# A change to a kernel

A Trainium2 kernel in raw Bass. Each change is traced through the code before it is run; then its result is given, and at the end why.

## The inputs

From the reference program:

~~~python
kernel_name = 'mk_flamingo_gated_d1_seqx_r4_7771a1'
~~~

The reference program's inputs, by name, type and shape:

~~~text
x: float32 [4, 1024, 256]
ctx_1024: float32 [4, 154, 256]
g_xattn: float32 [1]
g_ffn: float32 [1]
L0_xattn_Wq: float32 [256, 256]
L0_xattn_bq: float32 [256]
L0_xattn_Wk: float32 [256, 256]
L0_xattn_bk: float32 [256]
L0_xattn_Wv: float32 [256, 256]
L0_xattn_bv: float32 [256]
L0_xattn_Wo: float32 [256, 256]
L0_xattn_bo: float32 [256]
L0_ffn_w_fc: float32 [1024, 256]
L0_ffn_b_fc: float32 [1024]
L0_ffn_w_proj: float32 [256, 1024]
L0_ffn_b_proj: float32 [256]
~~~

## The kernel

This version passes the check below. Parts that the changes do not touch are left out, as marked.

~~~python
from contextlib import ExitStack
import concourse.bass as bass
from concourse import mybir
ALU = mybir.AluOpType
ACT = mybir.ActivationFunctionType
AX = mybir.AxisListType
F32 = mybir.dt.float32
BF16 = mybir.dt.bfloat16
I32 = mybir.dt.int32
P = 128
EXPONENT = 0x7F800000
TINY = 2.0 ** -126
ROUND_F32 = 1.5 * 2.0 ** 20
MASKED = -1.0e11
EPS = 1e-5
def build(nc, x, ctx_in, g_xattn, g_ffn, Wq, bq, Wk, bk, Wv, bv, Wo, bo, w_fc, b_fc, w_proj, b_proj, out):
    B, S, D = x.shape
    CTX = ctx_in.shape[1]
    HID = w_fc.shape[0]
    BLK = 32
    HEADS, DH = 16, 16
    KC = D // P
    XB, HB = D // BLK, HID // BLK
    HC = HID // P
    T = S // P
    GT = 4
    NG = T // GT
# ... lines 28 to 36 left out
    UNITS = [(rb, list(range(HG))) for rb in range(RB - 1)] + [(RB - 1, [0, 1]), (RB - 1, [2, 3])]
    NU = len(UNITS)
    KEYS = [min(32 * (rb + 1), CTX) for rb, _ in UNITS]
    SCORES = [(rb, par) for rb in range(RB) for par in range(2)]
    NS = len(SCORES)
# ... lines 42 to 44 left out
    with ExitStack() as stack:
        def sb(name, shape, dt=F32):
            return stack.enter_context(nc.sbuf_tensor(name, shape, dt))
        def ps(name, shape, dt=F32):
            return stack.enter_context(nc.psum_tensor(name, shape, dt))
        def sem(name):
            return stack.enter_context(nc.semaphore(name))
        ident_b = sb("ident_b", [P, P], BF16)
        ident_f = sb("ident_f", [P, P])
        fold = sb("fold", [P, 32])
# ... lines 55 to 67 left out
        tanh_g = sb("tanh_g", [P, 2])
# ... lines 69 to 78 left out
        wfcT = sb("wfcT", [P, KC, HID], BF16)
        wprojT = sb("wprojT", [P, HC, D], BF16)
# ... lines 81 to 99 left out
        mask_rden = sb("mask_rden", [P, 4, 4])
        outs = sb("outs", [P, 4, 4, DH])
# ... lines 102 to 108 stand in the diff
        rstd = sb("rstd", [P, GT])
        mr = sb("mr", [P, GT])
        shift = sb("shift", [P, GT])
        xn = sb("xn", [P, GT, D])
        x_amax = sb("x_amax", [P, GT, XB])
        x_exp = sb("x_exp", [P, GT, XB])
        x_magic = sb("x_magic", [P, GT, XB])
        xq = sb("xq", [P, GT, D], BF16)
        xqT = sb("xqT", [P, GT, KC, P], BF16)
        h = sb("h", [P, 4, HID])
        h_amax = sb("h_amax", [P, 2, HB])
        h_exp = sb("h_exp", [P, 2, HB])
        h_magic = sb("h_magic", [P, 2, HB])
        hq = sb("hq", [P, 4, HID], BF16)
        hqT = sb("hqT", [P, 2, HC, P], BF16)
        fc_ps = [ps(f"fc_ps{i}", [P, HALF]) for i in range(2)]
        hT_ps = [ps(f"hT_ps{i}", [P, HC, P], BF16) for i in range(2)]
        y_ps = ps("y_ps", [P, 512])
        xT_ps = ps("xT_ps", [P, GT, KC, P], BF16)
        att_a = ps("att_a", [P, 512])
        att_b = ps("att_b", [P, 512])
        score_ps = [att_a, att_b]
        rows_in, ctx_rows_in = sem("rows_in"), sem("ctx_rows_in")
        weights_in, wfc_in, wproj_in, small_in, bias_in = (
            sem(n) for n in ("weights_in", "wfc_in", "wproj_in", "small_in", "bias_in"))
        x_in = [sem(f"x_in{g}") for g in range(NG)]
        stored = [sem(f"stored{g}") for g in range(NG)]
# ... lines 136 to 139 left out
        w_amax_done, w_exp_done, w_magic_done, w_added, wq_done, wT_tr, wT_sb = (
            sem(n) for n in ("w_amax_done", "w_exp_done", "w_magic_done", "w_added", "wq_done", "wT_tr", "wT_sb"))
# ... lines 142 to 146 left out
        score_mm, max_done, probs_done, pT_tr, pT_sb, pv_mm, rden_done, mrden_done, outs_done, oT_mm, oT_sb = (
# ... lines 148 to 150 left out
        x1_done, bn_done, mv_done, rstd_step, rstd_done, xn_done = (
            sem(n) for n in ("x1_done", "bn_done", "mv_done", "rstd_step", "rstd_done", "xn_done"))
        x_amax_done, x_exp_done, x_magic_done, x_added, xq_done, xT_tr, xT_sb = (
            sem(n) for n in ("x_amax_done", "x_exp_done", "x_magic_done", "x_added", "xq_done", "xT_tr", "xT_sb"))
        fc_mm, gelu_done, h_amax_done, h_exp_done, h_magic_done, h_added, hq_done, hT_tr, hT_sb, y_mm = (
            sem(n) for n in ("fc_mm", "gelu_done", "h_amax_done", "h_exp_done", "h_magic_done", "h_added",
                             "hq_done", "hT_tr", "hT_sb", "y_mm"))
        y_free = sem("y_free")
        x_groups = x.rearrange("b (g n p) d -> (b g) p n d", p=P, g=NG)
        out_groups = out.rearrange("b (g n p) d -> (b g) p n d", p=P, g=NG)
        def group_of(view, b, g):
            return view[bass.ds(NG * b + g, 1), :, :, :].rearrange("o p n d -> (o p) n d")
# ... lines 163 to 166 left out
        def _(sp):
            def load_attention(b, later):
                if later:
                    sp.wait_ge(rowsn_done, b)
                    sp.wait_ge(ctxT_tr, b)
                sp.dma_start(ctx0[:, :], batch_rows(ctx_in, b, 0, P)).then_inc(ctx_rows_in, 16)
                sp.dma_start(ctx1[:, :], batch_rows(ctx_in, b, P, R1)).then_inc(ctx_rows_in, 16)
                sp.dma_start(rows0[:, :], batch_rows(x, b, FIRST, P)).then_inc(rows_in, 16)
# ... lines 175 to 185 stand in the diff
            sp.dma_start(wv_sb[:, :, :], Wv.rearrange("(c p) n -> p c n", p=P)).then_inc(weights_in, 16)
            sp.dma_start(wo_sb[:, :, :], Wo.rearrange("(c p) n -> p c n", p=P)).then_inc(weights_in, 16)
            load_x(0, 0, False)
            sp.dma_start(wproj_raw[:, :, :], w_proj.rearrange("(c p) k -> p c k", p=P)).then_inc(wproj_in, 16)
            load_x(0, 1, False)
# ... lines 191 to 202 stand in the diff
                nc.gpsimd.memset(a[:, :], 0.0).then_inc(zeroed, 1)
            nc.gpsimd.memset(rowsT[:, :, :], 0.0).then_inc(zeroed, 1)
# ... lines 205 to 221 left out
            def att_rstd(b):
                pool.wait_ge(a_mv_done, 2 * b + 2)
                nc.gpsimd.tensor_tensor(a_ve[:, :], a_mv[:, :, 1], eps[:, 0:2], ALU.add).then_inc(a_rstd_step, 1)
# ... lines 225 to 227 left out
                nc.gpsimd.tensor_tensor(a_mr[:, :], a_mv[:, :, 0], a_rstd[:, :], ALU.mult).then_inc(a_rstd_step, 1)
                pool.wait_ge(a_rstd_step, 3 * b + 3)
# ... lines 230 to 245 stand in the diff
                pool.wait_ge(mv_done, n + 1)
                nc.gpsimd.tensor_tensor(ve[:, :], mv[:, :, 1], eps[:, :], ALU.add).then_inc(rstd_step, 1)
# ... lines 248 to 250 left out
                nc.gpsimd.tensor_tensor(mr[:, :], mv[:, :, 0], rstd[:, :], ALU.mult).then_inc(rstd_step, 1)
# ... lines 252 to 261 left out
            pool.wait_ge(bias_split, 3)
            nc.gpsimd.tensor_tensor(bias_rest[:, 1, :], bias_rest[:, 0, :], bias_hi[:, 1, :], ALU.subtract)\
# ... lines 264 to 281 stand in the diff
                else:
                    pe.wait_ge(resa_done, b)
                for c in range(KC):
# ... lines 285 to 295 stand in the diff
                for c in range(KC):
                    for k in range(KC):
# ... lines 298 to 309 stand in the diff
                for k in range(KC):
# ... lines 311 to 316 stand in the diff
                    mean = att_b[64 * (hg % 2):64 * (hg % 2) + 64, hg // 2:hg // 2 + 1]
# ... lines 318 to 323 stand in the diff
                i.then_inc(resm_mm, 1)
            def scores(b, s):
                rb, par = SCORES[s]
                n, keys, bank = NS * b + s, BKEYS[rb], score_ps[par]
# ... lines 328 to 334 left out
                part = slice(64 * par, 64 * par + 64)
# ... lines 336 to 342 left out
            def turn_probs(b, u):
                rb, gs = UNITS[u]
# ... lines 345 to 349 left out
                for i, hg in enumerate(gs):
                    at = prob_at(rb, hg)
# ... lines 352 to 354 left out
                    if keys > P:
                        last = tr(att_a[0:keys - P, (2 + i) * P:(3 + i) * P], probs[:, at + P:at + keys],
                                  ident_f[:, :])
                last.then_inc(pT_tr, 1)
            def weigh_values(b, u):
# ... lines 360 to 367 stand in the diff
                              start=True, stop=(keys <= P))
                    if keys > P:
                        last = mm(att_b[:, i * (VG + 1):(i + 1) * (VG + 1)], probsT[0:keys - P, 2 + i, :],
                                  v1[:, hg, :], start=False, stop=True)
                last.then_inc(pv_mm, 1)
# ... lines 373 to 378 stand in the diff
                              start=True, stop=True)
                last.then_inc(oT_mm, 1)
            def project_attention(b):
                pe.wait_ge(oT_sb, NU * b + NU)
                for t in range(2):
                    first = R1 + P * t
                    for c in range(KC):
                        last = mm(att_a[:, t * D:(t + 1) * D], attT[:, c, first:first + P], wo_sb[:, c, :],
                                  start=(c == 0), stop=(c == KC - 1))
                last.then_inc(resa_mm, 1)
            def turn_x(b, g):
                pe.wait_ge(xq_done, NG * b + g + 1)
                for t in range(GT):
                    for c in range(KC):
                        last = tr(xT_ps[:, t, c, :], xq[:, t, c * P:(c + 1) * P], ident_b[:, :])
                last.then_inc(xT_tr, 1)
            def fc(b, t, first):
                n = T * b + t
                if t % GT == 0:
                    pe.wait_ge(xT_sb, NG * b + t // GT + 1)
                for s in range(2):
                    if not (first and t == 0):
                        pe.wait_ge(gelu_done, 2 * n - 1 + s)
                    cols = slice(s * HALF, (s + 1) * HALF)
                    mm(fc_ps[s][:, :], ones_b[:, :], bias3[:, cols], start=True, stop=False)
                    for c in range(KC):
                        last = mm(fc_ps[s][:, :], xqT[:, t % GT, c, :], wfcT[:, c, cols], start=False,
                                  stop=(c == KC - 1))
                    last.then_inc(fc_mm, 1)
            def turn_h(b, t):
                pe.wait_ge(hq_done, T * b + t + 1)
                for c in range(HC):
                    last = tr(hT_ps[t % 2][:, c, :], hq[:, t % 4, c * P:(c + 1) * P], ident_b[:, :])
                last.then_inc(hT_tr, 1)
            def proj(b, t):
                n = T * b + t
                pe.wait_ge(y_free, n + 1)
                mm(y_ps[:, 0:D], ones_b[:, :], bias3[:, HID:HID + D], start=True, stop=False)
                pe.wait_ge(hT_sb, n + 1)
                for c in range(HC):
# ... lines 419 to 447 stand in the diff
            for k in range(2):
                pe.wait_ge(wq_done, 1)
                for c in range(HC):
                    last = tr(hT_ps[k][:, c, :], hq[:, c // 4, (c % 4) * D + k * P:(c % 4) * D + (k + 1) * P],
                              ident_b[:, :])
                last.then_inc(wT_tr, 1)
            for k in range(2):
                pe.wait_ge(wq_done, 2)
                pe.wait_ge(wT_sb, k + 1)
                for c in range(HC):
                    last = tr(hT_ps[k][:, c, :], hq[:, 2 + k, c * P:(c + 1) * P], ident_b[:, :])
                last.then_inc(wT_tr, 1)
            turn_x(0, 0)
# ... lines 461 to 468 stand in the diff
            body(B - 1, False)
        @block.scalar
        def _(act):
            run = nc.scalar.activation
            def norm_rows(b):
                act.wait_ge(rows_in, 32 * b + 32)
                act.wait_ge(a_rstd_done, b + 1)
                run(rowsn0[:, :], rows0[:, :], ACT.Identity, bias=a_shift[:, 0:1], scale=a_rstd[:, 0:1])
                run(rowsn1[:, :], rows1[:, :], ACT.Identity, bias=a_shift[0:R1, 1:2], scale=a_rstd[0:R1, 1:2])\
                    .then_inc(rowsn_done, 1)
            def copy_ctxT(b):
                act.wait_ge(ctxT_tr, b + 1)
                run(ctxT[:, :, :], att_a[:, 0:KC * CTX], ACT.Copy).then_inc(ctxT_sb, 1)
            def copy_kT(b):
                act.wait_ge(k_mm, b + 1)
                for c in range(KC):
                    last = run(kT[:, c, :], att_a[:, c * CTX:(c + 1) * CTX], ACT.Identity, bias=bk_sb[:, c:c + 1])
                last.then_inc(kT_sb, 1)
            def copy_qT(b):
                act.wait_ge(q_mm, b + 1)
                for c in range(KC):
                    last = run(qT[:, c, :], att_b[:, c * ROWS:(c + 1) * ROWS], ACT.Identity, bias=bq_sb[:, c:c + 1])
                last.then_inc(qT_sb, 1)
# ... lines 492 to 500 left out
            def copy_probsT(b, u):
# ... lines 502 to 508 left out
            def norm_x(b, g):
                act.wait_ge(rstd_done, NG * b + g + 1)
                for t in range(GT):
                    last = run(xn[:, t, :], xt[:, g, t, :], ACT.Identity, bias=shift[:, t:t + 1],
                               scale=rstd[:, t:t + 1])
                last.then_inc(xn_done, 1)
            def copy_xT(b, g):
                act.wait_ge(xT_tr, NG * b + g + 1)
                run(xqT[:, :, :, :], xT_ps[:, :, :, :], ACT.Copy).then_inc(xT_sb, 1)
            def gelu(b, t):
                n = T * b + t
                for s in range(2):
                    act.wait_ge(fc_mm, 2 * n + s + 1)
                    run(h[:, t % 4, s * HALF:(s + 1) * HALF], fc_ps[s][:, :], ACT.Gelu).then_inc(gelu_done, 1)
            def copy_hT(b, t):
# ... lines 524 to 552 stand in the diff
            act.dma_start(bv_rows[:, :], bv[None, :].broadcast_to([P, D])).then_inc(small_in, 16)
            act.dma_start(bo_rows[:, :], bo[None, :].broadcast_to([P, D])).then_inc(small_in, 16)
            act.dma_start(gates[:, 0:1], g_xattn[None, :].broadcast_to([P, 1])).then_inc(small_in, 16)
            act.dma_start(gates[:, 1:2], g_ffn[None, :].broadcast_to([P, 1])).then_inc(small_in, 16)
# ... lines 557 to 570 left out
            for r, (need, part) in enumerate(((1, bias_hi[:, 0, :]), (3, bias_hi[:, 1, :]), (4, bias_rest[:, 1, :]))):
                act.wait_ge(bias_split, need)
                run(bias3[32 * r:32 * r + 1, 0:HID].rearrange("a (w k) -> a w k", k=HB),
                    part[:, 0:HID].rearrange("a (k w) -> a w k", w=BLK), ACT.Copy)
                run(bias3[32 * r:32 * r + 1, HID:HID + D], part[:, HID:HID + D], ACT.Copy).then_inc(bias3_done, 1)
            for k in range(2):
                act.wait_ge(wT_tr, k + 1)
                run(wfcT[:, k, :], hT_ps[k][:, :, :], ACT.Copy).then_inc(wT_sb, 1)
            for k in range(2):
                act.wait_ge(wT_tr, k + 3)
                run(wprojT[:, :, k * P:(k + 1) * P], hT_ps[k][:, :, :], ACT.Copy).then_inc(wT_sb, 1)
            norm_x(0, 0)
            copy_xT(0, 0)
            gelu(0, 0); gelu(0, 1)
            for u in range(NU):
                copy_probsT(0, u)
            with act.Fori(0, B - 1) as b:
# ... lines 588 to 590 left out
        def _(dve):
            tt, ts, red = nc.vector.tensor_tensor, nc.vector.tensor_scalar, nc.vector.tensor_reduce
            def att_stats(b):
                dve.wait_ge(rows_in, 32 * b + 32)
                nc.vector.bn_stats(a_bn[:, 0, :], rows0[:, :]).then_inc(a_bn_done, 1)
                nc.vector.bn_stats(a_bn[0:R1, 1, :], rows1[:, :]).then_inc(a_bn_done, 1)
                dve.drain()
                nc.vector.bn_aggr(a_mv[:, 0, :], a_bn[:, 0, :]).then_inc(a_mv_done, 1)
                nc.vector.bn_aggr(a_mv[0:R1, 1, :], a_bn[0:R1, 1, :]).then_inc(a_mv_done, 1)
            def copy_rowsT(b):
                dve.wait_ge(rowsT_tr, b + 1)
                nc.vector.tensor_copy(rowsT[:, :, 0:CTX],
                                      att_b[:, 0:KC * ROWS].rearrange("p (c r) -> p c r", c=KC)[:, :, 0:CTX])\
                    .then_inc(rowsT_sb, 1)
            def spread_q(b):
                dve.wait_ge(qT_sb, b + 1)
                for c in range(KC):
                    q = qT[:, c, :].rearrange("p (o n r) -> p o n r", o=1, r=32)
                    last = tt(qdiag[:, c, :, :, :].rearrange("p n j r -> p j n r"), q.broadcast_to([P, 4, RB, 32]),
                              query_mask[:, :, None, None].broadcast_to([P, 4, RB, 32]), ALU.mult)
                last.then_inc(q_sb, 1)
            def copy_v(b):
                dve.wait_ge(v_mm, b + 1)
                tt(v0[:, :, 0:VG], att_a[:, 0:D].rearrange("p (g n) -> p g n", g=HG),
                   bv_rows[:, :].rearrange("p (g n) -> p g n", g=HG), ALU.add)
                tt(v1[:, :, 0:VG], att_a[0:R1, D:2 * D].rearrange("p (g n) -> p g n", g=HG),
                   bv_rows[0:R1, :].rearrange("p (g n) -> p g n", g=HG), ALU.add).then_inc(v_sb, 1)
            def spread_mean(b):
                dve.wait_ge(mean_mm, b + 1)
                nc.vector.tensor_copy(attT[:, :, 0:P], att_b[:, 0:KC, None].broadcast_to([P, KC, P]))\
                    .then_inc(mean_sb, 1)
            def mean_residual(b, later):
                dve.wait_ge(resm_mm, b + 1)
                if later:
                    dve.wait_ge(x1_done, NG * b)
                nc.vector.scalar_tensor_tensor(out=res_mean[:, :], in0=att_a[:, 0:D], scalar=tanh_g[:, 0:1],
                                               in1=gated_bo[:, :], op0=ALU.mult, op1=ALU.add).then_inc(resm_done, 1)
            def max_scores(b, s):
                rb, par = SCORES[s]
                keys = BKEYS[rb]
                dve.wait_ge(score_mm, NS * b + s + 1)
                red(neg_max[:, rb, par, :], score_ps[par][:, 0:2 * keys].rearrange("p (g k) -> p g k", k=keys),
                    AX.X, ALU.max, negate=True).then_inc(max_done, 1)
            def weigh_outs(b, u):
# ... lines 635 to 640 left out
                tt(mask_rden[:, 0:gs, :], head_mask[:, None, :].broadcast_to([P, gs, 4]),
                   rden[:, 0:gs, None].broadcast_to([P, gs, 4]), ALU.mult).then_inc(mrden_done, 1)
                dve.wait_ge(mrden_done, n + 1)
                tt(outs[:, 0:gs, :, :], pv[:, :, 0:VG].rearrange("p g (j d) -> p g j d", j=4),
                   mask_rden[:, 0:gs, :, None].broadcast_to([P, gs, 4, DH]), ALU.mult).then_inc(outs_done, 1)
            def copy_oT(b, u):
                rb, gs = UNITS[u]
                w = KEYS[u] - 32 * rb
                dve.wait_ge(oT_mm, NU * b + u + 1)
                c0, c1 = gs[0] // 2, gs[-1] // 2 + 1
                src = att_b[:, 384:448].rearrange("p (c r) -> p c r", c=KC)
                nc.vector.tensor_copy(attT[:, c0:c1, P + 32 * rb:P + 32 * rb + w], src[:, c0:c1, 0:w])\
                    .then_inc(oT_sb, 1)
            def att_residual(b):
                dve.wait_ge(resa_mm, b + 1)
                nc.vector.scalar_tensor_tensor(out=res_att[:, :, :], in0=att_a[:, :].rearrange("p (t d) -> p t d", t=2),
                                               scalar=tanh_g[:, 0:1],
                                               in1=gated_bo[:, None, :].broadcast_to([P, 2, D]),
                                               op0=ALU.mult, op1=ALU.add).then_inc(resa_done, 1)
            def stats_x(b, g):
                n = NG * b + g
                dve.wait_ge(x1_done, n + 1)
                for t in range(GT):
                    nc.vector.bn_stats(bn[:, t, :], xt[:, g, t, :]).then_inc(bn_done, 1)
                dve.drain()
# ... lines 666 to 672 stand in the diff
                    apply_absolute_value=True).then_inc(x_amax_done, 1)
                dve.wait_ge(x_amax_done, n + 1)
                ts(x_exp[:, :, :].bitcast(I32), x_amax[:, :, :].bitcast(I32), EXPONENT, None, ALU.bitwise_and)\
# ... lines 676 to 743 stand in the diff
            dve.wait_ge(mask_step, 1)
            dve.wait_ge(const_done, 5)
            for q in range(4):
                part = slice(32 * q, 32 * q + 32)
# ... lines 748 to 764 left out
            for i, loaded in enumerate(((wfc_in, 64), (wproj_in, 16))):
                dve.wait_ge(*loaded)
                n, k = (HC, XB) if i == 0 else (KC, HB)
                red(w_amax[:, i, :].rearrange("p (c k) -> p c k", k=k), raw[i], AX.X, ALU.max,
                    apply_absolute_value=True).then_inc(w_amax_done, 1)
# ... lines 770 to 773 left out
                ts(w_magic[:, i, :], w_exp[:, i, :], TINY, ROUND_F32, ALU.max, ALU.mult).then_inc(w_magic_done, 1)
                dve.wait_ge(w_magic_done, i + 1)
                magic = w_magic[:, i, :].rearrange("p (c o k) -> p c o k", c=n, o=1).broadcast_to([P, n, BLK, k])
                summed = h[:, 2 * i:2 * i + 2, :].rearrange("p a f -> p (a f)").rearrange("p (c w k) -> p c w k", c=n, k=k)
                quant = hq[:, 2 * i:2 * i + 2, :].rearrange("p a f -> p (a f)").rearrange("p (c w k) -> p c w k", c=n, k=k)
                tt(summed, raw[i].rearrange("p c k w -> p c w k"), magic, ALU.add).then_inc(w_added, 1)
# ... lines 780 to 788 stand in the diff
            body(B - 1, False)
# ... lines 790 to 792 left out
def kernel(**inputs):
# ... lines 794 to 798 left out
    for name in _INS:
        a = np.ascontiguousarray(inputs[name])
        arrays[f"in_{name}"] = a
        args.append(nc.dram_tensor(f"in_{name}", a.shape, mybir.dt.from_np(a.dtype), kind="ExternalInput").ap())
    x = inputs["x"]
    args.append(nc.dram_tensor("out_0", x.shape, mybir.dt.from_np(x.dtype), kind="ExternalOutput").ap())
    build(nc, *args)
    return run_bass_kernel_spmd(nc, [arrays], core_ids=[0]).results[0]["out_0"]
~~~

## The check

Each version is built for the chip and then run in the instruction-level simulator with its race detector on. The run must end, and the outputs must be finite and agree with the reference within bounds. A version can fail by a data race, a semaphore race, a deadlock, NaN or inf, wrong values, a read of memory that it has not written, or a refusal by the build. The simulator fills memory that was never written with NaN and refuses most reads of bytes that still belong to an earlier tile.

## Change 1, to the kernel above

~~~diff
--- before.py
+++ after.py
@@ -102,7 +102,9 @@
         attT = sb("attT", [P, KC, P + ROWS])
         res_mean = sb("res_mean", [P, D])
         res_att = sb("res_att", [P, 2, D])
+        xin = sb("xin", [P, NG, GT, D])
         xt = sb("xt", [P, NG, GT, D])
+        result = sb("result", [P, NG, GT, D])
         bn = sb("bn", [P, GT, 6])
         mv = sb("mv", [P, GT, 2])
         ve = sb("ve", [P, GT])
@@ -175,11 +177,11 @@
                 sp.dma_start(rows1[:, :], batch_rows(x, b, FIRST + P, R1)).then_inc(rows_in, 16)
             def load_x(b, g, later):
                 if later:
-                    sp.wait_ge(stored[g], 16 * b)
-                sp.dma_start(xt[:, g, :, :], group_of(x_groups, b, g)).then_inc(x_in[g], 16)
+                    sp.wait_ge(x1_done, NG * (b - 1) + g + 1)
+                sp.dma_start(xin[:, g, :, :], group_of(x_groups, b, g)).then_inc(x_in[g], 16)
             def store(b, g):
                 sp.wait_ge(y_free, 1 + T * b + GT * (g + 1))
-                sp.dma_start(group_of(out_groups, b, g), xt[:, g, :, :]).then_inc(stored[g], 16)
+                sp.dma_start(group_of(out_groups, b, g), result[:, g, :, :]).then_inc(stored[g], 16)
             load_attention(0, False)
             sp.dma_start(wk_sb[:, :, :], Wk.rearrange("(c p) n -> p c n", p=P)).then_inc(weights_in, 16)
             sp.dma_start(wq_sb[:, :, :], Wq.rearrange("(c p) n -> p c n", p=P)).then_inc(weights_in, 16)
@@ -191,12 +193,13 @@
             with sp.Fori(0, B - 1) as b:
                 load_attention(b + 1, True)
                 for g in range(NG):
+                    load_x(b + 1, g, True)
+                for g in range(NG):
                     store(b, g)
-                    load_x(b + 1, g, True)
             for g in range(NG):
                 store(B - 1, g)
             for g in range(NG):
-                sp.wait_ge(stored[g], 16 * B)
+                sp.wait_ge(stored[g], 16 * B + 16)
         @block.gpsimd
         def _(pool):
             for a in (ident_b, ident_f, first_causal, bias3):
@@ -230,16 +233,18 @@
                 nc.gpsimd.tensor_tensor(a_shift[:, :], a_mr[:, :], minus_one[:, 0:2], ALU.mult).then_inc(a_rstd_done, 1)
             def add_residual(b, g):
                 pool.wait_ge(x_in[g], 16 * b + 16)
+                if not (isinstance(b, int) and b == 0):
+                    pool.wait_ge(y_free, T * (b - 1) + GT * (g + 1) + 1)
                 if g == 0:
                     pool.wait_ge(resm_done, b + 1)
-                    nc.gpsimd.tensor_tensor(xt[:, g, :, :], xt[:, g, :, :],
+                    nc.gpsimd.tensor_tensor(xt[:, g, :, :], xin[:, g, :, :],
                                             res_mean[:, None, :].broadcast_to([P, GT, D]), ALU.add)\
                         .then_inc(x1_done, 1)
                 else:
-                    nc.gpsimd.tensor_tensor(xt[:, g, 0:2, :], xt[:, g, 0:2, :],
+                    nc.gpsimd.tensor_tensor(xt[:, g, 0:2, :], xin[:, g, 0:2, :],
                                             res_mean[:, None, :].broadcast_to([P, 2, D]), ALU.add)
                     pool.wait_ge(resa_done, b + 1)
-                    nc.gpsimd.tensor_tensor(xt[:, g, 2:4, :], xt[:, g, 2:4, :], res_att[:, :, :], ALU.add)\
+                    nc.gpsimd.tensor_tensor(xt[:, g, 2:4, :], xin[:, g, 2:4, :], res_att[:, :, :], ALU.add)\
                         .then_inc(x1_done, 1)
             def ffn_rstd(b, g):
                 n = NG * b + g
@@ -264,18 +269,18 @@
                 .then_inc(bias_split, 1)
             add_residual(0, 0)
             ffn_rstd(0, 0)
+            add_residual(0, 1)
             with pool.Fori(0, B - 1) as b:
-                add_residual(b, 1)
+                att_rstd(b + 1)
                 ffn_rstd(b, 1)
-                att_rstd(b + 1)
                 add_residual(b + 1, 0)
                 ffn_rstd(b + 1, 0)
-            add_residual(B - 1, 1)
+                add_residual(b + 1, 1)
             ffn_rstd(B - 1, 1)
         @block.tensor
         def _(pe):
             mm, tr = nc.tensor.matmul, nc.tensor.transpose
-            def att_project(b):
+            def turn_ctx(b):
                 pe.wait_ge(ctx_rows_in, 32 * b + 32)
                 if isinstance(b, int) and b == 0:
                     pe.wait_ge(const_done, 2)
@@ -285,11 +290,13 @@
                     tr(att_a[:, c * CTX:c * CTX + P], ctx0[:, c * P:(c + 1) * P], ident_f[:, :])
                     i = tr(att_a[:, c * CTX + P:(c + 1) * CTX], ctx1[:, c * P:(c + 1) * P], ident_f[0:R1, 0:R1])
                 i.then_inc(ctxT_tr, 1)
+            def turn_rows(b):
                 pe.wait_ge(rowsn_done, b + 1)
                 for c in range(KC):
                     tr(att_b[:, c * ROWS:c * ROWS + P], rowsn0[:, c * P:(c + 1) * P], ident_f[:, :])
                     i = tr(att_b[:, c * ROWS + P:c * ROWS + CTX], rowsn1[:, c * P:(c + 1) * P], ident_f[0:R1, 0:R1])
                 i.then_inc(rowsT_tr, 1)
+            def project_k(b):
                 pe.wait_ge(ctxT_sb, b + 1)
                 if isinstance(b, int) and b == 0:
                     pe.wait_ge(weights_in, 64)
@@ -298,12 +305,14 @@
                         i = mm(att_a[:, c * CTX:(c + 1) * CTX], wk_sb[:, k, c * P:(c + 1) * P], ctxT[:, k, :],
                                start=(k == 0), stop=(k == KC - 1))
                 i.then_inc(k_mm, 1)
+            def project_q(b):
                 pe.wait_ge(rowsT_sb, b + 1)
                 for c in range(KC):
                     for k in range(KC):
                         i = mm(att_b[:, c * ROWS:(c + 1) * ROWS], wq_sb[:, k, c * P:(c + 1) * P], rowsT[:, k, :],
                                start=(k == 0), stop=(k == KC - 1))
                 i.then_inc(q_mm, 1)
+            def project_v(b):
                 pe.wait_ge(kT_sb, b + 1)
                 for k in range(KC):
                     mm(att_a[:, 0:D], ctxT[:, k, 0:P], wv_sb[:, k, :], start=(k == 0), stop=(k == KC - 1))
@@ -311,6 +320,7 @@
                     i = mm(att_a[0:R1, D:2 * D], ctxT[:, k, P:CTX], wv_sb[:, k, :], start=(k == 0),
                            stop=(k == KC - 1))
                 i.then_inc(v_mm, 1)
+            def mean_values(b):
                 pe.wait_ge(qT_sb, b + 1)
                 pe.wait_ge(v_sb, b + 1)
                 for hg in range(HG):
@@ -318,6 +328,7 @@
                     mm(mean, v0[:, hg, 0:VG], inv_ctx[:, :], start=True, stop=False)
                     i = mm(mean, v1[:, hg, 0:VG], inv_ctx[0:R1, :], start=False, stop=True)
                 i.then_inc(mean_mm, 1)
+            def project_mean(b):
                 pe.wait_ge(mean_sb, b + 1)
                 for c in range(KC):
                     i = mm(att_a[:, 0:D], attT[:, c, 0:P], wo_sb[:, c, :], start=(c == 0), stop=(c == KC - 1))
@@ -360,8 +371,6 @@
                 rb, gs = UNITS[u]
                 n, keys = NU * b + u, KEYS[u]
                 pe.wait_ge(pT_sb, n + 1)
-                if u >= 1:
-                    pe.wait_ge(oT_sb, n)
                 for i, hg in enumerate(gs):
                     k = min(keys, P)
                     last = mm(att_b[:, i * (VG + 1):(i + 1) * (VG + 1)], probsT[0:k, i, :], v0[0:k, hg, :],
@@ -373,6 +382,8 @@
             def turn_outs(b, u):
                 rb, gs = UNITS[u]
                 pe.wait_ge(outs_done, NU * b + u + 1)
+                if u >= 1:
+                    pe.wait_ge(oT_sb, NU * b + u)
                 for i, hg in enumerate(gs):
                     part = slice(64 * (hg % 2), 64 * (hg % 2) + 64)
                     last = mm(att_b[part, 384 + 32 * (hg // 2):416 + 32 * (hg // 2)], outs[:, i, :, :], fold[:, :],
@@ -419,29 +430,62 @@
                     last = mm(y_ps[:, 0:D], hqT[:, t % 2, c, :], wprojT[:, c, :], start=False, stop=(c == HC - 1))
                 last.then_inc(y_mm, 1)
             def body(b, more):
-                fc(b, 2, False); fc(b, 3, False)
-                turn_h(b, 0); turn_h(b, 1); proj(b, 0); proj(b, 1)
-                turn_x(b, 1)
-                if more:
-                    att_project(b + 1)
-                fc(b, 4, False); fc(b, 5, False)
-                if more:
-                    for s in range(NS):
-                        scores(b + 1, s)
-                turn_h(b, 2); turn_h(b, 3); proj(b, 2); proj(b, 3)
-                fc(b, 6, False); fc(b, 7, False)
-                if more:
-                    for u in range(3):
-                        turn_probs(b + 1, u); weigh_values(b + 1, u); turn_outs(b + 1, u)
-                turn_h(b, 4); turn_h(b, 5); proj(b, 4); proj(b, 5)
-                if more:
-                    turn_x(b + 1, 0)
-                    fc(b + 1, 0, False); fc(b + 1, 1, False)
-                    for u in range(3, NU):
-                        turn_probs(b + 1, u); weigh_values(b + 1, u); turn_outs(b + 1, u)
-                    project_attention(b + 1)
-                turn_h(b, 6); turn_h(b, 7); proj(b, 6); proj(b, 7)
-            att_project(0)
+                for k in range(T):
+                    turn_h(b, k)
+                    if k == 0 and more:
+                        turn_ctx(b + 1)
+                    if k == 1 and more:
+                        project_q(b + 1)
+                    if k == 3 and more:
+                        scores(b + 1, 0); scores(b + 1, 1)
+                    if k == 4 and more:
+                        scores(b + 1, 4); scores(b + 1, 5)
+                    if k == 5 and more:
+                        turn_probs(b + 1, 0)
+                    if k == 6 and more:
+                        weigh_values(b + 1, 1); turn_probs(b + 1, 2)
+                    if k == 7 and more:
+                        turn_outs(b + 1, 3); weigh_values(b + 1, 4); turn_probs(b + 1, 5)
+                    if k + 2 < T:
+                        fc(b, k + 2, False)
+                    elif more:
+                        fc(b + 1, k + 2 - T, False)
+                    if k == 0 and more:
+                        project_k(b + 1)
+                    if k == 1 and more:
+                        project_v(b + 1)
+                    if k == 2 and more:
+                        mean_values(b + 1)
+                    if k == 3 and more:
+                        scores(b + 1, 2)
+                    if k == 4 and more:
+                        scores(b + 1, 6); scores(b + 1, 7)
+                    if k == 5 and more:
+                        weigh_values(b + 1, 0); turn_probs(b + 1, 1)
+                    if k == 6 and more:
+                        turn_outs(b + 1, 1); weigh_values(b + 1, 2); turn_probs(b + 1, 3)
+                    if k == 7 and more:
+                        turn_outs(b + 1, 4); weigh_values(b + 1, 5)
+                    proj(b, k)
+                    if k == 0 and more:
+                        turn_rows(b + 1)
+                    if k == 1:
+                        turn_x(b, 1)
+                    if k == 2 and more:
+                        project_mean(b + 1)
+                    if k == 3 and more:
+                        scores(b + 1, 3)
+                    if k == 4 and more:
+                        scores(b + 1, 8); scores(b + 1, 9)
+                    if k == 5 and more:
+                        turn_x(b + 1, 0)
+                        turn_outs(b + 1, 0)
+                    if k == 6 and more:
+                        turn_outs(b + 1, 2); weigh_values(b + 1, 3); turn_probs(b + 1, 4)
+                    if k == 7 and more:
+                        turn_outs(b + 1, 5)
+                        project_attention(b + 1)
+            turn_ctx(0); turn_rows(0); project_k(0); project_q(0); project_v(0); mean_values(0); project_mean(0)
             pe.wait_ge(masks_done, 1)
             for s in range(NS):
                 scores(0, s)
@@ -461,8 +505,12 @@
             pe.wait_ge(bias3_done, 3)
             pe.wait_ge(wT_sb, 4)
             fc(0, 0, True); fc(0, 1, True)
+            turn_probs(0, 0)
             for u in range(NU):
-                turn_probs(0, u); weigh_values(0, u); turn_outs(0, u)
+                weigh_values(0, u)
+                if u + 1 < NU:
+                    turn_probs(0, u + 1)
+                turn_outs(0, u)
             project_attention(0)
             with pe.Fori(0, B - 1) as b:
                 body(b, True)
@@ -524,29 +572,42 @@
                 act.wait_ge(hT_tr, T * b + t + 1)
                 run(hqT[:, t % 2, :, :], hT_ps[t % 2][:, :, :], ACT.Copy).then_inc(hT_sb, 1)
             def body(b, more):
-                gelu(b, 2); gelu(b, 3)
-                copy_hT(b, 0); copy_hT(b, 1)
-                norm_x(b, 1)
-                copy_xT(b, 1)
-                if more:
-                    norm_rows(b + 1); copy_ctxT(b + 1); copy_kT(b + 1); copy_qT(b + 1)
-                gelu(b, 4); gelu(b, 5)
-                if more:
-                    for s in range(NS):
-                        exp_scores(b + 1, s)
-                copy_hT(b, 2); copy_hT(b, 3)
-                gelu(b, 6); gelu(b, 7)
-                if more:
-                    for u in range(3):
-                        copy_probsT(b + 1, u)
-                copy_hT(b, 4); copy_hT(b, 5)
-                if more:
-                    norm_x(b + 1, 0)
-                    copy_xT(b + 1, 0)
-                    gelu(b + 1, 0); gelu(b + 1, 1)
-                    for u in range(3, NU):
-                        copy_probsT(b + 1, u)
-                copy_hT(b, 6); copy_hT(b, 7)
+                for k in range(T):
+                    if k == 1:
+                        norm_x(b, 1)
+                    if k == 5 and more:
+                        norm_x(b + 1, 0)
+                    if k == 4 and more:
+                        exp_scores(b + 1, 4); exp_scores(b + 1, 5)
+                    copy_hT(b, k)
+                    if k == 0 and more:
+                        copy_ctxT(b + 1)
+                    if k == 1 and more:
+                        copy_qT(b + 1)
+                    if k == 4 and more:
+                        exp_scores(b + 1, 6); exp_scores(b + 1, 7); exp_scores(b + 1, 8); exp_scores(b + 1, 9)
+                    if k == 5 and more:
+                        copy_probsT(b + 1, 0)
+                    if k == 6 and more:
+                        copy_probsT(b + 1, 2)
+                    if k == 7 and more:
+                        copy_probsT(b + 1, 5)
+                    if k + 2 < T:
+                        gelu(b, k + 2)
+                    elif more:
+                        gelu(b + 1, k + 2 - T)
+                    if k == 0 and more:
+                        norm_rows(b + 1); copy_kT(b + 1)
+                    if k == 1:
+                        copy_xT(b, 1)
+                    if k == 3 and more:
+                        for s in range(4):
+                            exp_scores(b + 1, s)
+                    if k == 5 and more:
+                        copy_probsT(b + 1, 1)
+                        copy_xT(b + 1, 0)
+                    if k == 6 and more:
+                        copy_probsT(b + 1, 3); copy_probsT(b + 1, 4)
             as_cols = "(c p) -> p c"
             act.dma_start(bk_sb[:, :], bk.rearrange(as_cols, p=P), allow_slow_non_contiguous=True).then_inc(small_in, 16)
             act.dma_start(bq_sb[:, :], bq.rearrange(as_cols, p=P), allow_slow_non_contiguous=True).then_inc(small_in, 16)
@@ -666,7 +727,7 @@
                 for t in range(GT):
                     last = nc.vector.bn_aggr(mv[:, t, :], bn[:, t, :])
                 last.then_inc(mv_done, 1)
-            def quant_x(b, g):
+            def quant_x_scale(b, g):
                 n = NG * b + g
                 dve.wait_ge(xn_done, n + 1)
                 red(x_amax[:, :, :], xn[:, :, :].rearrange("p t (k w) -> p t k w", w=BLK), AX.X, ALU.max,
@@ -676,68 +737,124 @@
                     .then_inc(x_exp_done, 1)
                 dve.wait_ge(x_exp_done, n + 1)
                 ts(x_magic[:, :, :], x_exp[:, :, :], TINY, ROUND_F32, ALU.max, ALU.mult).then_inc(x_magic_done, 1)
+            def quant_x_add(b, g):
+                n = NG * b + g
                 dve.wait_ge(x_magic_done, n + 1)
                 magic = x_magic[:, :, None, :].broadcast_to([P, GT, BLK, XB])
-                xqv = xq[:, :, :].rearrange("p t (w k) -> p t w k", k=XB)
                 xnv = xn[:, :, :].rearrange("p t (k w) -> p t w k", w=BLK)
                 tt(xnv, xnv, magic, ALU.add).then_inc(x_added, 1)
+            def quant_x_subtract(b, g):
+                n = NG * b + g
                 dve.wait_ge(x_added, n + 1)
-                tt(xqv, xnv, magic, ALU.subtract).then_inc(xq_done, 1)
-            def quant_h(b, j):
-                for t in (2 * j, 2 * j + 1):
-                    dve.wait_ge(gelu_done, 2 * (T * b + t) + 2)
-                    red(h_amax[:, t % 2, :], h[:, t % 4, :].rearrange("p (w k) -> p k w", k=HB), AX.X, ALU.max,
-                        apply_absolute_value=True).then_inc(h_amax_done, 1)
-                n = T // 2 * b + j
-                dve.wait_ge(h_amax_done, 2 * n + 2)
-                ts(h_exp[:, :, :].bitcast(I32), h_amax[:, :, :].bitcast(I32), EXPONENT, None, ALU.bitwise_and)\
+                magic = x_magic[:, :, None, :].broadcast_to([P, GT, BLK, XB])
+                tt(xq[:, :, :].rearrange("p t (w k) -> p t w k", k=XB),
+                   xn[:, :, :].rearrange("p t (k w) -> p t w k", w=BLK), magic, ALU.subtract).then_inc(xq_done, 1)
+            def quant_h_max(b, t):
+                n = T * b + t
+                dve.wait_ge(gelu_done, 2 * n + 2)
+                red(h_amax[:, t % 2, :], h[:, t % 4, :].rearrange("p (w k) -> p k w", k=HB), AX.X, ALU.max,
+                    apply_absolute_value=True).then_inc(h_amax_done, 1)
+            def quant_h_scale(b, t):
+                n = T * b + t
+                dve.wait_ge(h_amax_done, n + 1)
+                ts(h_exp[:, t % 2, :].bitcast(I32), h_amax[:, t % 2, :].bitcast(I32), EXPONENT, None, ALU.bitwise_and)\
                     .then_inc(h_exp_done, 1)
                 dve.wait_ge(h_exp_done, n + 1)
-                ts(h_magic[:, :, :], h_exp[:, :, :], TINY, ROUND_F32, ALU.max, ALU.mult).then_inc(h_magic_done, 1)
+                ts(h_magic[:, t % 2, :], h_exp[:, t % 2, :], TINY, ROUND_F32, ALU.max, ALU.mult)\
+                    .then_inc(h_magic_done, 1)
+            def quant_h_add(b, t):
+                n = T * b + t
                 dve.wait_ge(h_magic_done, n + 1)
-                views = []
-                for t in (2 * j, 2 * j + 1):
-                    hv = h[:, t % 4, :].rearrange("p (w k) -> p w k", k=HB)
-                    qv = hq[:, t % 4, :].rearrange("p (w k) -> p w k", k=HB)
-                    magic = h_magic[:, t % 2, None, :].broadcast_to([P, BLK, HB])
-                    views.append((qv, hv, magic))
-                    tt(hv, hv, magic, ALU.add).then_inc(h_added, 1)
-                for i, (qv, hv, magic) in enumerate(views):
-                    dve.wait_ge(h_added, 2 * n + i + 1)
-                    tt(qv, hv, magic, ALU.subtract).then_inc(hq_done, 1)
+                hv = h[:, t % 4, :].rearrange("p (w k) -> p w k", k=HB)
+                tt(hv, hv, h_magic[:, t % 2, None, :].broadcast_to([P, BLK, HB]), ALU.add).then_inc(h_added, 1)
+            def quant_h_subtract(b, t):
+                n = T * b + t
+                dve.wait_ge(h_added, n + 1)
+                tt(hq[:, t % 4, :].rearrange("p (w k) -> p w k", k=HB),
+                   h[:, t % 4, :].rearrange("p (w k) -> p w k", k=HB),
+                   h_magic[:, t % 2, None, :].broadcast_to([P, BLK, HB]), ALU.subtract).then_inc(hq_done, 1)
             def add_y(b, t):
+                g = t // GT
+                if t % GT == 0:
+                    dve.wait_ge(stored[g], 16 * b + 16)
                 dve.wait_ge(y_mm, T * b + t + 1)
-                nc.vector.scalar_tensor_tensor(out=xt[:, t // GT, t % GT, :], in0=y_ps[:, 0:D], scalar=tanh_g[:, 1:2],
-                                               in1=xt[:, t // GT, t % GT, :], op0=ALU.mult, op1=ALU.add)\
+                nc.vector.scalar_tensor_tensor(out=result[:, g, t % GT, :], in0=y_ps[:, 0:D], scalar=tanh_g[:, 1:2],
+                                               in1=xt[:, g, t % GT, :], op0=ALU.mult, op1=ALU.add)\
                     .then_inc(y_free, 1)
             def body(b, more):
-                quant_h(b, 0)
-                stats_x(b, 1)
-                add_y(b, 0); add_y(b, 1)
-                quant_x(b, 1)
-                if more:
-                    att_stats(b + 1); copy_rowsT(b + 1); spread_q(b + 1); copy_v(b + 1)
-                    spread_mean(b + 1); mean_residual(b + 1, True)
-                quant_h(b, 1)
-                if more:
-                    for s in range(NS):
-                        max_scores(b + 1, s)
-                add_y(b, 2); add_y(b, 3)
-                quant_h(b, 2)
-                if more:
-                    stats_x(b + 1, 0)
-                    for u in range(3):
-                        weigh_outs(b + 1, u); copy_oT(b + 1, u)
-                add_y(b, 4); add_y(b, 5)
-                if more:
-                    quant_x(b + 1, 0)
-                quant_h(b, 3)
-                if more:
-                    for u in range(3, NU):
-                        weigh_outs(b + 1, u); copy_oT(b + 1, u)
-                    att_residual(b + 1)
-                add_y(b, 6); add_y(b, 7)
+                for k in range(T):
+                    at, t = (b, k + 1) if k + 1 < T else (b + 1, 0)
+                    quant = k + 1 < T or more
+                    if quant:
+                        quant_h_max(at, t)
+                    if k == 0 and more:
+                        att_stats(b + 1)
+                    if k == 1 and more:
+                        copy_rowsT(b + 1)
+                    if k == 3 and more:
+                        mean_residual(b + 1, True)
+                        max_scores(b + 1, 0)
+                    if k == 4 and more:
+                        max_scores(b + 1, 4)
+                    if k == 5 and more:
+                        quant_x_scale(b + 1, 0)
+                    if k == 6 and more:
+                        weigh_outs(b + 1, 1)
+                    if k == 7 and more:
+                        weigh_outs(b + 1, 4); copy_oT(b + 1, 3)
+                    if quant:
+                        quant_h_scale(at, t)
+                    if k == 0:
+                        stats_x(b, 1)
+                    if k == 1:
+                        quant_x_scale(b, 1)
+                    if k == 2 and more:
+                        spread_q(b + 1)
+                    if k == 3 and more:
+                        max_scores(b + 1, 1)
+                    if k == 4 and more:
+                        max_scores(b + 1, 5)
+                    if k == 5 and more:
+                        quant_x_add(b + 1, 0)
+                    if quant:
+                        quant_h_add(at, t)
+                    if k == 1:
+                        quant_x_add(b, 1)
+                    if k == 2 and more:
+                        copy_v(b + 1)
+                    if k == 3 and more:
+                        max_scores(b + 1, 2)
+                    if k == 4 and more:
+                        stats_x(b + 1, 0)
+                        max_scores(b + 1, 6); max_scores(b + 1, 7)
+                    if k == 5 and more:
+                        quant_x_subtract(b + 1, 0)
+                        weigh_outs(b + 1, 0)
+                    if k == 6 and more:
+                        weigh_outs(b + 1, 2); copy_oT(b + 1, 1)
+                    if k == 7 and more:
+                        weigh_outs(b + 1, 5); copy_oT(b + 1, 4)
+                    if quant:
+                        quant_h_subtract(at, t)
+                    if k == 1:
+                        quant_x_subtract(b, 1)
+                    if k == 2 and more:
+                        spread_mean(b + 1)
+                    if k == 3 and more:
+                        max_scores(b + 1, 3)
+                    if k == 4 and more:
+                        max_scores(b + 1, 8); max_scores(b + 1, 9)
+                    add_y(b, k)
+                    if k == 5 and more:
+                        copy_oT(b + 1, 0)
+                    if k == 6 and more:
+                        weigh_outs(b + 1, 3); copy_oT(b + 1, 2)
+                    if k == 7 and more:
+                        copy_oT(b + 1, 5)
+                        att_residual(b + 1)
             dve.sem_inc(y_free, 1)
+            for g in range(NG):
+                dve.sem_inc(stored[g], 16)
             dve.wait_ge(zeroed, 14)
             att_stats(0)
             nc.vector.memset(head_mask[:, :], 0.0).then_inc(mask_step, 1)
@@ -780,9 +897,15 @@
                 dve.wait_ge(w_added, i + 1)
                 tt(quant, summed, magic, ALU.subtract).then_inc(wq_done, 1)
             stats_x(0, 0)
-            quant_x(0, 0)
+            quant_x_scale(0, 0); quant_x_add(0, 0); quant_x_subtract(0, 0)
             for u in range(NU):
                 weigh_outs(0, u); copy_oT(0, u)
+                if u == 2:
+                    quant_h_max(0, 0); quant_h_scale(0, 0)
+                if u == 3:
+                    quant_h_add(0, 0)
+                if u == 4:
+                    quant_h_subtract(0, 0)
             att_residual(0)
             with dve.Fori(0, B - 1) as b:
                 body(b, True)
~~~

### Trace

1. Hunks in order.
- New SBUF tensors `xin` and `result`, each `[P, NG, GT, D]`.
- `load_x` fills `xin` and waits on `x1_done`; `store` reads `result`.
- SP loop: both loads, then both stores; the final wait becomes `16 * B + 16`.
- `add_residual` reads `xin`, writes `xt`, waits on `y_free`.
- Pool loop reordered; `add_residual(0, 1)` moves to the prologue.
- `att_project` is split into seven functions (`att_a`, `att_b`).
- `weigh_values` loses `pe.wait_ge(oT_sb, n)`; `turn_outs` gains it.
- PE `body` and prologue reordered.
- ACT `body` reordered.
- `quant_x` and `quant_h` split; `h_exp_done` and `h_magic_done` now count per tile.
- `add_y` writes `result` and waits on `stored[g]`.
- DVE `body` reordered; `dve.sem_inc(stored[g], 16)` added; tile 0 is quantised in the prologue.

2. Sizes. The old body runs tiles 0 to 7, so T = 8 and NG = 2. With D = HEADS·DH = 256, each new tensor is 2·4·256·4 = 8 KiB per partition. The SBUF total cannot be formed, since several allocations are left out. `att_b` is `[P, 512]` fp32, 2 KiB per partition, the size of one bank.

3. Can a load overwrite `xin` early? `load_x(b, g)` waits `x1_done >= 2(b-1)+g+1`. For b=1 this is 1 (g=0) and 2 (g=1); for b=3, g=1 it is 6. The k-th increment comes from the k-th `add_residual`, and the pool order is still (0,0), (0,1), (1,0), (1,1). For g=1 the increment sits on the second add, on the same partitions as the first. Every read follows `pool.wait_ge(x_in[g], 16 * b + 16)`. The counts match.

4. Can `xt` be rewritten while `add_y` reads it? `y_free` starts at 1, and `add_y(b, t)` lifts it to 8b+t+2. `add_residual(1, 0)` waits 0+4+1 = 5, which is `add_y(0, 3)`. `add_residual(1, 1)` waits 9, which is `add_y(0, 7)`. Those are the last readers of each group, and `norm_x` lies upstream of them through `xq_done`, `fc` and `y_mm`.

5. `result` and `stored`. `add_y(0, 0)` waits 16, met by the `sem_inc`. `add_y(1, 0)` waits 32, met by `store(0, 0)`. After B stores the value is 16B+16, as the final wait asks. One DMA is in flight per semaphore, since `store(1, g)` needs `y_free` from after the wait for 32. One open point: the Trainium skill, "DMA: Bandwidth & Descriptors", says a DMA's semaphore must be 0 at its first DMA use, and `stored[g]` is 16 at `store(0, g)`. Whether the build enforces that is not visible in the code. At run time it is first met after tile 3 of batch 0.

6. The moved `oT_sb` wait, prologue, batch 0. The PE order is now `turn_probs(0,0)`, `weigh_values(0,0)`, `turn_probs(0,1)`, `turn_outs(0,0)`, `weigh_values(0,1)`, `turn_probs(0,2)`, `turn_outs(0,1)`.
- `turn_outs(0,0)` writes `att_b[part, 384 + ...]` and raises `oT_mm` to 1.
- DVE `copy_oT(0,0)` waits `oT_mm >= 1` and reads `att_b[:, 384:448]` on all 128 partitions.
- The next PE work, `weigh_values(0,1)`, writes `att_b[:, i * (VG + 1):(i + 1) * (VG + 1)]` on all 128 partitions. Its only wait is `pe.wait_ge(pT_sb, n + 1)`, that is 2.
- `pT_sb` reaches 2 from ACT `copy_probsT(0,1)`, fed by `turn_probs(0,1)`, which was issued before `turn_outs(0,0)`.

Does anything put `copy_oT(0,0)` before this write? The old line `pe.wait_ge(oT_sb, n)` did so with n = 1, and it is removed. Its replacement, `pe.wait_ge(oT_sb, NU * b + u)`, stands in `turn_outs(0,1)`, after `weigh_values(0,1)` has been issued. The `outs_done >= 1` wait in `turn_outs(0,0)` covers `weigh_outs(0,0)` only, which precedes `copy_oT(0,0)` on DVE. The waits of `turn_probs` and `copy_probsT` are left out. The columns differ, but the Trainium skill, "PSUM — Partial Sum Buffer", states that a TensorE write and a VectorE read in one bank and quadrant collide even at disjoint columns. By the printed lines, both accesses are released by the end of `turn_outs(0,0)` and nothing orders them.

7. The same pair recurs. In the prologue it does so for u = 1 to 5. In the loop, between `turn_outs(b + 1, 0)` and `weigh_values(b + 1, 1)` stands `turn_h(b, 6)`, whose `hq_done` comes from `quant_h_subtract` at DVE k=5, ahead of `copy_oT(b + 1, 0)`, so that gives no order.

8. Other accesses of these banks. `weigh_values(u+1)` overwrites what `weigh_outs(u)` reads, but follows `turn_outs(u)` and its `outs_done` wait. `turn_probs(u+1)` rewrites `att_a` after `weigh_values(u)` waited `pT_sb >= u+1`. `turn_outs(u)` against `copy_oT(u-1)` is closed by the new wait. The split projections keep their waits and their order per bank.

9. Does a hang come before step 6? DVE `quant_h_max(0, 0)` at u=2 waits `gelu_done >= 2`; ACT runs `gelu(0, 0)` before any `copy_probsT`, and PE runs `fc(0, 0, True)` before `turn_probs(0, 0)`. Pool `add_residual(0, 1)` waits `resa_done >= 1` after `ffn_rstd(0, 0)` is issued, so it holds nothing the prologue needs.

10. Loop cycles, printed waits only.
- k=0: `stats_x(b, 1)` needs `x1_done = 2b+2`, produced before the trip.
- k=1: `project_q` needs `copy_rowsT`, preceded on DVE only by `quant_h_max(b, 2)`, whose `gelu` ran at ACT k=0.
- k=2: `fc(b, 4)` needs `copy_xT(b, 1)` from ACT k=1.
- k=4: `stats_x(b + 1, 0)` needs `add_residual(b + 1, 0)`, which needs `mean_residual` and `add_y(b, 3)`, both from k=3.
- k=7: `turn_h(b, 7)` needs `weigh_outs(2)` and `copy_oT(1)` on DVE first, and PE issued their producers at k=6.

No cycle appears. The waits inside `scores` and `exp_scores` are left out.

11. Quantiser counts. Tiles are handled in order n = 8b+t, with one increment each of `h_amax_done`, `h_exp_done`, `h_magic_done`, `h_added` and `hq_done`, and each wait asks n+1. `copy_xT(b, 1)` overwrites `xqT` after `turn_x(b, 1)`, which follows `fc(b, 3)` on PE; the Trainium skill, "TensorE: Matmul & The Clock Gate", states that matmuls start and end in program order.

12. Weighing. The unordered PE write and DVE read of bank `att_b` in step 6 exists on every schedule and is reached in the prologue of batch 0, before any store. The preset `stored[g]` of step 5 is only a possible fault and, unless the build refuses it, is met later. The forecast is a PSUM bank conflict between `weigh_values(0, 1)` and `copy_oT(0, 0)`, reported as a data race.

Verdict before the run: it fails with a data race (chance of passing: 10 in 100).

### Result

The version failed with a data race.

~~~text
PsumBankConflict: PSUM bank conflict (core 0): PE WRITE(att_b) and the earlier DVE READ(att_b) both use PSUM bank 7, partitions 0-31, and nothing orders them: the earlier instruction is DVE instruction #64 and engine PE is only synchronized with DVE instructions through #63.
Prior Instruction I-1824 : DVE TensorCopy wait:S[oT_mm]>=1 out=[dt.float32@attT_set+128:[[576, 128], [288, 2], [1, 32]]] in=[dt.float32@att_b_set+384:[[512, 128], [1, 64]]]  update:S[oT_sb]++1
Current Instruction I-479 :  PE Matmult wait:S[pT_sb]>=2 out=[dt.float32@att_b_set:[[512, 128], [1, 65]]] in=[dt.float32@v0_set:[[260, 64], [1, 65]], dt.float32@probsT_set:[[512, 64], [1, 128]]] start_tensor_calc=True stop_tensor_calc=True tile_size=(64, 128) tile_position=(0, 0) 
~~~

## Trying a fix

Steps 6 and 7 found it: I-479 is `weigh_values(0, 1)`, released by `pT_sb` at 2, and I-1824 is `copy_oT(0, 0)`. The `oT_sb` wait must return to `weigh_values`; DVE must then run each `copy_oT(u - 1)` before `weigh_outs(u)`, or the loop deadlocks.

~~~diff
--- before.py
+++ after.py
@@ -372,4 +372,6 @@
                 n, keys = NU * b + u, KEYS[u]
                 pe.wait_ge(pT_sb, n + 1)
+                if u >= 1:
+                    pe.wait_ge(oT_sb, n)
                 for i, hg in enumerate(gs):
                     k = min(keys, P)
@@ -802,5 +804,5 @@
                         weigh_outs(b + 1, 1)
                     if k == 7 and more:
-                        weigh_outs(b + 1, 4); copy_oT(b + 1, 3)
+                        copy_oT(b + 1, 3); weigh_outs(b + 1, 4)
                     if quant:
                         quant_h_scale(at, t)
@@ -832,7 +834,7 @@
                         weigh_outs(b + 1, 0)
                     if k == 6 and more:
-                        weigh_outs(b + 1, 2); copy_oT(b + 1, 1)
+                        copy_oT(b + 1, 1); weigh_outs(b + 1, 2)
                     if k == 7 and more:
-                        weigh_outs(b + 1, 5); copy_oT(b + 1, 4)
+                        copy_oT(b + 1, 4); weigh_outs(b + 1, 5)
                     if quant:
                         quant_h_subtract(at, t)
@@ -849,5 +851,5 @@
                         copy_oT(b + 1, 0)
                     if k == 6 and more:
-                        weigh_outs(b + 1, 3); copy_oT(b + 1, 2)
+                        copy_oT(b + 1, 2); weigh_outs(b + 1, 3)
                     if k == 7 and more:
                         copy_oT(b + 1, 5)
~~~

Each `weigh_values(u)` with u >= 1 now follows `copy_oT(u - 1)`, for which `oT_sb` reaches exactly `NU * b + u`. The restored wait could deadlock the loop, but the four swaps put every copy ahead of the `weigh_outs` that needs the held matmul, and PE issues `turn_outs(u - 1)` first. No memory or increment is added. The preset `stored[g]` and the waits in left-out lines of `scores`, `turn_probs` and `exp_scores` remain the main risks. Chance of passing: 80 in 100.

The patched version passed the check.

The run confirms that the restored wait, with the four swaps, orders the pair in prologue and loop; the patched version was not run on a chip. It cures the fault and gives up the overlap of `weigh_values(u)` with `copy_oT(u - 1)`. The `oT_sb` wait in `turn_outs` is now redundant. "or the loop deadlocks" rests on the left-out waits of `weigh_outs`, likely on `pv_mm`; no run tested the swaps alone.

## Why change 1 failed

The deciding rule comes from the message and from the PSUM page cited in step 6: accesses by two engines must be ordered per bank and quadrant, not per address. That page reports error status 1004 and mostly wrong data for the reader, so a chip would be harmed when the two overlap (not run). Before the change, `pe.wait_ge(oT_sb, n)` stood ahead of the matmuls in `weigh_values` and protected them.

The trace in hindsight. Step 6 decided it, and step 7 rightly extended it to the loop for `weigh_values(b + 1, 1)` and `copy_oT(b + 1, 0)`. Step 6 left open the waits of `turn_probs` and `copy_probsT`; the message settles that they give no order here. Step 10 left out the waits inside `scores` and `exp_scores`; the patched version ran through its loop without a hang. The doubt of step 5 is settled for the check: the build accepted the preset `stored[g]`, and the patched version passed with it; its effect on a chip is not run. The failing run stopped before the loop pair of step 7; the patched version reached it and passed.

To carry over. When a wait is moved between TensorE functions or their order is interleaved, list every tensor region in the same PSUM bank and check each TensorE write against other engines' reads and writes in the same bank and quadrant, not only of the same columns.
